# A change to a kernel

A Trainium2 kernel in raw Bass for eight cores. Each change is traced through the code before it is run; then its result is given, and at the end why.

## The inputs

From the reference program:

~~~python
kernel_name = 'mk_seq_preln_d1_jaxref_r8_7c46b5'
~~~

The reference program's inputs, by name, type and shape, before any split over the cores:

~~~text
L0_attn_x: float32 [1, 2048, 128]
L0_attn_Wq: float32 [128, 128]
L0_attn_Wkv: float32 [256, 128]
L0_attn_Wo: float32 [128, 128]
L0_ffn_w_gate: float32 [352, 128]
L0_ffn_w_up: float32 [352, 128]
L0_ffn_w_down: float32 [128, 352]
~~~

## The kernel

This version passes the check below. Parts that the changes do not touch are left out, as marked.

~~~python
from contextlib import ExitStack
import concourse.bass as bass
from concourse import mybir
F32 = mybir.dt.float32
BF16 = mybir.dt.bfloat16
I32 = mybir.dt.int32
U32 = mybir.dt.uint32
ALU = mybir.AluOpType
ACT = mybir.ActivationFunctionType
AX_X = mybir.AxisListType.X
P = 128
CORES = 8
N, D = 2048, 128
HEADS, DH = 16, 8
PAIRS = HEADS // 2
INNER = 352
BLOCK = 16
LN_EPS = 1e-5
DEN_EPS = 1e-8
MASKED = -3.0e38
CHUNK = 512
TILES = CHUNK // P
CHUNKS = N // CHUNK
KEY_TILES = N // P
OWN = N // CORES
SEGS = OWN // P
SUB = P // CORES
SUBS = OWN // SUB
GROUP = 2 * SUB
STRIP = GROUP * CORES
GROUPS = P // GROUP
QUAD = 4
QUADS = HEADS // QUAD
PARTS_MAX = 4
Q_PARTS = (0, 0, 1, 1, 0, 2)
K_PARTS = (0, 1, 0, 1, 2, 0)
PRODUCTS = len(Q_PARTS)
MAX_ROW = 2 * DH * PRODUCTS
ONES_BY_VEC = 3
BANKS = 7
ACC_BANK = BANKS
P_RING = 12
HALF = INNER // 2
EXPONENT = 0x7F800000
ROUND_BASE = 1.5 * 2.0 ** 22
TIE_DOWN = 1.0 - 2.0 ** -22
W_ROWS = 88
W_TILES = 2 * INNER // W_ROWS
W_JOBS = W_TILES // 2
Q_STEPS = 9
WARM_UP = 40
WARM_STEP = 3
DOWN_ROWS = HALF // 2
DOWN_TILES = INNER // DOWN_ROWS
UNITS = [(s, g) for s in range(SEGS) for g in range(QUADS)]
SETUPS = ("q", *range(CHUNKS))
SPLIT_ON_VEC = ("q", 0, 1)
POOL_STEPS = (6, 7, 8)
ACT_LOADS = (1,)
POOL_SPREADS = (("q", 1), (0, 2), (0, 5), (1, 1), (2, 1), (2, 2))
def block_no(b):
    return SETUPS.index(b)
def block_tiles(b):
    return SEGS if b == "q" else TILES
def quant_engine(job, i):
    return "pool" if i in POOL_STEPS and not (job[0] in "xh" and job[1] == SEGS - 1) else "vec"
def spread_queue(b, r):
    return "pool" if (b, r) in POOL_SPREADS else "sync"
def score_banks(s):
    banks = []
    for r in range(GROUPS):
        keys = STRIP * (GROUPS * s + r + 1)
        for n in range(keys // CHUNK):
            banks.append([(r, n * CHUNK, CHUNK, (n + 1) * CHUNK == keys, n)])
    banks.append([(r, STRIP * (GROUPS * s + r), STRIP, True, PARTS_MAX - 1) for r in range(0, GROUPS, 2)])
    return sorted(banks, key=bank_chunk)
def bank_chunk(bank):
    return max((k0 + w - 1) // CHUNK for _, k0, w, _, _ in bank)
def prob_subs(s, kt):
    return range(max(s * SUBS // SEGS, kt), (s + 1) * SUBS // SEGS)
def prob_width(s, kt):
    return SUB * len(prob_subs(s, kt))
def key_tiles(s):
    return (s + 1) * KEY_TILES // SEGS
def on_diagonal(s, kt):
    return kt >= s * KEY_TILES // SEGS
ENGINES = ("pe", "act", "vec", "pool", "sp", "dma")
START = {"pe": 6.6, "act": 1.0, "vec": 4.3, "pool": 2.7, "sp": 0.7, "dma": 0.9}
LATENCY = 0.2
SAME_ENGINE = 0.1
LOAD_LATENCY = 2.2
DMA_LATENCY = 1.3
DMA_US = 0.6
POOL_DMA_US = 0.8
ISSUE_US = 0.42
SPREAD_US = 0.55
LOAD_US = {"q": 0.6, "w": 1.2, "wf": 2.4}
CHUNK_LOAD_US = 1.25
QUANT_US = (0.33, 0.08, 0.12, 0.25, 0.16, 0.16, 0.25, 0.25, 0.25)
JOBS = [("w", r) for r in range(W_JOBS)] + [("wd", r) for r in range(2)]
JOBS += [(name, m, half) for name in "xh" for m in range(SEGS) for half in range(2)]
STAGES = {
    "load_w": (("act", ISSUE_US), ("dma", LOAD_US["w"])), "load_wf": (("sp", 2 * ISSUE_US), ("dma", LOAD_US["wf"])),
    "warm": (("pe", 0.165),), "qp_zero": (("pool", 1.85),), "ones": (("act", 5.6),),
    "counts": (("pool", 0.25),), "ln_rstd": (("pool", 1.2),),
    "proj_v": (("pe", 0.87), ("act", 0.5)), "part_1": (("act", 0.52),), "part_2": (("act", 0.52),),
    "max": (("vec", 0.1), ("pool", 0.9)), "max_T": (("pe", 0.25), ("act", 0.55)),
    "acc": (("act", 0.2),), "out_T": (("pe", 0.11), ("vec", 0.5)), "attn_T": (("pe", 0.11), ("act", 0.2)),
    "out_proj": (("pe", 0.22), ("vec", 0.2)), "f_stats": (("vec", 0.4),), "f_rstd": (("pool", 1.2),),
    "f_norm": (("vec", 0.26),), "f_T": (("pe", 0.11), ("act", 0.2)), "gate_up": (("pe", 0.6), ("act", 0.25), ("vec", 0.55)),
    "h_T": (("pe", 0.22), ("act", 0.28)), "down_0": (("pe", 0.43),), "down": (("pe", 0.43), ("vec", 0.2), ("sp", DMA_US)),
    "w_T": (("pe", 0.45), ("act", 0.4)), "wd_T": (("pe", 0.43), ("act", 0.5)),
}
SHARED_USERS = {"x_T", "proj", "proj_v", "max_T", "out_T", "attn_T", "out_proj", "f_T", "gate_up", "h_T", "down_0", "down",
                "w_T", "wd_T"}
NO_BANK = {"pv", "warm", "down"}
IN_ORDER = {"load", "counts", "ln_stats", "ln_rstd", "ln_norm", "proj", "rest_1", "part_2", "part_3", "max"}
BANK_SHARE = {"score": 2, "prob": 5}
def spreads(b, queue=None):
    which = Q_PARTS if b == "q" else K_PARTS
    return [(r, part) for r, part in enumerate(which) if queue in (None, spread_queue(b, r))]
def whole_in_bank(b):
    return b in SPLIT_ON_VEC[1:]
def stages(step):
    kind, *a = step
    if kind == "score":
        u, j = a
        bank = score_banks(UNITS[u][0])[j]
        return ("pe", 0.215 + 0.107 * sum(diag for *_, diag, _ in bank)), ("vec", 0.65)
    if kind in ("prob", "pv"):
        u, kt = a
        n = prob_width(UNITS[u][0], kt)
        if kind == "pv":
            return ("pe", 0.01 + n * 0.00167),
        return ("pe", 0.01 + 4 * n / 2400 + 0.04 * on_diagonal(UNITS[u][0], kt)), ("act", 0.08 + 4 * n / 1200)
    if kind == "quant":
        job, i = a
        by = quant_engine(job, i)
        width = {"x": 0.25, "h": 0.72, "w": 1.0, "wd": 0.72}[job[0]]
        return (by, (0.06 + QUANT_US[i] * width) * (1 if by == "vec" else 2.6)),
    if kind == "load":
        return ("act" if a[0] in ACT_LOADS else "sp", ISSUE_US), ("dma", LOAD_US.get(a[0], CHUNK_LOAD_US))
    if kind == "spread":
        return (("sp", DMA_US) if spread_queue(*a) == "sync" else ("pool", POOL_DMA_US)), ("dma", SPREAD_US)
    if kind in ("ln_stats", "ln_norm"):
        return ("vec", 0.12 + 0.28 * block_tiles(a[0]) if kind == "ln_stats" else 0.26 * block_tiles(a[0])),
    if kind == "x_T":
        return ("pe", 0.11 * block_tiles(a[0])), ("act", 0.05 + 0.11 * block_tiles(a[0]))
    if kind == "proj":
        if a[0] == "q":
            return ("pe", 0.43), ("vec", 0.6)
        return ("pe", 0.86), ("act", 0.48 if whole_in_bank(a[0]) else 0.96)
    if kind in ("rest_1", "part_3"):
        return ("vec" if a[0] in SPLIT_ON_VEC else "pool", 0.6 if a[0] in SPLIT_ON_VEC else 1.25),
    return STAGES[kind]
def drained_by(step):
    if step[0] == "proj" and whole_in_bank(step[1]):
        return ("rest_1", step[1]), "vec"
    if step[0] in ("score", "out_T", "out_proj", "gate_up", "down") or step == ("proj", "q"):
        return step, "vec"
    return step, "act"
def needs(step, eng):
    kind, *a = step
    def after(*before, extra=0.0, by=None):
        return [(before, by or stages(before)[-1][0], extra)]
    if kind == "load" and a[0] in ACT_LOADS and eng == "act":
        return after("load_w", by="act")
    if kind == "ones":
        return [need for c in ACT_LOADS for need in after("load", c, by="act")]
    if kind == "load_wf" and eng == "sp":
        return after("load", CHUNKS - 1, by="sp")
    if kind == "ln_stats":
        return after("load", a[0], extra=LOAD_LATENCY) + (after("ln_norm", SETUPS[block_no(a[0]) - 2])
                                                         if block_no(a[0]) >= 2 else [])
    if kind == "proj_v" and eng == "act":
        return after("part_2", a[0])
    if kind == "proj" and a[0] == "q" and eng == "pe":
        return after("x_T", "q") + after("load_w", extra=LOAD_LATENCY)
    if kind == "counts" and a[0] == 0:
        return after("load_w", extra=LOAD_LATENCY)
    if kind == "spread" and eng != "dma":
        b, r = a
        part = (Q_PARTS if b == "q" else K_PARTS)[r]
        first = ("part_1" if b == "q" else "proj", b)
        part_there = [(first, "act", 0.0)] if part == 0 else after(("part_2", "part_3")[part - 1], b)
        return part_there + (after("qp_zero") if b == "q" else [])
    if kind == "score" and eng == "pe":
        blocks = ["q", bank_chunk(score_banks(UNITS[a[0]][0])[a[1]])]
        return after("ones") + [need for b in blocks for r, _ in spreads(b) for need in after("spread", b, r, extra=DMA_LATENCY)]
    if kind == "max" and eng == "vec":
        return [need for j in range(len(score_banks(UNITS[a[0]][0]))) for need in after("score", a[0], j)]
    if kind == "prob":
        u, kt = a
        if eng == "pe":
            return after("max_T", u)
        i = PROBS.index((u, kt))
        return after("pv", *PROBS[i - P_RING]) if i >= P_RING else []
    if kind == "pv":
        u, kt = a
        c = kt // TILES
        return (after("prob", u, kt) + after("proj_v", c) + after("counts", c) +
                (after("acc", u - 1) if kt == 0 and u > 0 else []))
    if kind == "acc":
        return after("pv", a[0], key_tiles(UNITS[a[0]][0]) - 1) + ([(("out_T", a[0] - 1), "pe", 0.0)] if a[0] > 0 else [])
    if kind == "attn_T" and eng == "pe":
        return [need for g in range(QUADS) for need in after("out_T", UNITS.index((a[0], g)))]
    if kind == "quant":
        job, i = a
        if i > 0:
            return after("quant", job, i - 1, extra=SAME_ENGINE)
        if job[0] in "xh":
            return after("f_norm", job[1]) if job[0] == "x" else after("gate_up", *job[1:])
        return after("load_wf", extra=LOAD_LATENCY)
    if eng == "pe" and kind in ("f_T", "h_T", "w_T", "wd_T"):
        jobs = {"f_T": [("x", *a, half) for half in range(2)], "h_T": [("h", *a)],
                "w_T": [("w", r) for r in range(W_JOBS)], "wd_T": [("wd", r) for r in range(2)]}[kind]
        return [need for job in jobs for need in after("quant", job, Q_STEPS - 1)]
    if kind == "gate_up" and eng == "pe":
        return after("f_T", a[0]) + after("w_T", 0) + after("w_T", 1)
    if kind == "down_0":
        return after("h_T", a[0], 0) + after("wd_T")
    if kind == "down" and eng == "pe":
        return after("h_T", a[0], 1) + after("down_0", a[0])
    if kind == "warm":
        return {"start": [], "x": after("out_proj", SEGS - 1), "h": after("gate_up", SEGS - 1, 0)}[a[0]]
    chain = {"ln_rstd": "ln_stats", "ln_norm": "ln_rstd", "x_T": "ln_norm", "proj": "x_T", "proj_v": "x_T", "part_1": "proj",
             "part_2": "rest_1", "part_3": "part_2", "out_T": "acc", "out_proj": "attn_T", "f_stats": "out_proj",
             "f_rstd": "f_stats", "f_norm": "f_rstd", "max_T": "max"}
    if kind == "rest_1":
        return [(("part_1" if a[0] == "q" else "proj", a[0]), "act", 0.0)]
    if kind in chain and eng == stages(step)[0][0]:
        return after(chain[kind], *a)
    return []
WARM_STEPS = [(where, i) for where, count in (("start", 44), ("x", 26), ("h", 26)) for i in range(count)]
PROBS = [(u, kt) for u, (s, _) in enumerate(UNITS) for kt in range(key_tiles(s))]
def all_steps():
    steps = [(kind, b) for kind in ("load", "ln_stats", "ln_rstd", "ln_norm", "x_T", "proj", "rest_1", "part_2", "part_3")
             for b in SETUPS]
    steps += [(kind, c) for kind in ("counts", "proj_v") for c in range(CHUNKS)]
    steps += [("warm", *w) for w in WARM_STEPS]
    steps += [("qp_zero",), ("ones",), ("load_w",), ("load_wf",), ("part_1", "q"), ("w_T", 0), ("w_T", 1), ("wd_T",)]
    steps += [("spread", b, r) for part in range(3) for b in SETUPS for r, p in spreads(b) if p == part]
    steps += [("score", u, j) for u, (s, _) in enumerate(UNITS) for j in range(len(score_banks(s)))]
    steps += [(kind, *p) for kind in ("prob", "pv") for p in PROBS]
    steps += [(kind, u) for kind in ("max", "max_T", "acc", "out_T") for u in range(len(UNITS))]
    steps += [("quant", job, i) for job in JOBS for i in range(Q_STEPS)]
    steps += [(kind, m) for kind in ("attn_T", "out_proj", "f_stats", "f_rstd", "f_norm", "f_T", "down_0", "down")
              for m in range(SEGS)]
    return steps + [(kind, m, half) for kind in ("gate_up", "h_T") for m in range(SEGS) for half in range(2)]
URGENT = -100.0
URGENT_PATIENCE = 0.6
PATIENCE = {"pe": 0.13, "act": 0.58, "vec": 0.03, "pool": 0.19, "sp": 0.07, "dma": 0.0}
RANK = {"score": -5.81, "max": -20.66, "ffn": 6.82, "weights": 41.99, "setup": (-15.0, -14.0, -13.0, -12.0, -11.0), "proj_v": 5.9,
        "pv_lag": -0.43}
def rank(step):
    kind, *a = step
    if kind == "score":
        u, j = a
        return u + RANK["score"] + j / 100
    if kind in ("max", "max_T"):
        return a[0] + RANK["max"]
    if kind in ("prob", "pv"):
        return a[0] + a[1] / key_tiles(UNITS[a[0]][0]) - (RANK["pv_lag"] if kind == "pv" else 0)
    if kind in ("acc", "out_T"):
        return a[0] - 2.0
    if kind == "quant":
        job, i = a
        if job[0] in ("w", "wd"):
            return RANK["weights"] + 0.01 * JOBS.index(job)
        return RANK["ffn"] if job[1] < SEGS - 1 else URGENT + 0.1 * job[2]
    if kind in ("w_T", "wd_T", "load_wf"):
        return RANK["weights"]
    if step == ("f_norm", SEGS - 1):
        return URGENT - 1
    if kind in ("attn_T", "out_proj", "f_stats", "f_rstd", "f_norm", "f_T", "gate_up", "h_T", "down_0", "down"):
        return RANK["ffn"] if a[0] < SEGS - 1 else URGENT
    if kind == "warm":
        return 1000.0
    if kind in ("load_w", "qp_zero", "ones"):
        return RANK["setup"][0] - 1.0
    if kind in ("proj_v", "counts"):
        return RANK["setup"][block_no(a[0])] + RANK["proj_v"]
    return RANK["setup"][block_no(a[0])]
def make_orders():
    steps = all_steps()
    tasks = [(step, eng) for step in steps for eng, _ in stages(step)]
    time_of = {(step, eng): us for step in steps for eng, us in stages(step)}
    before, followers = {}, {task: [] for task in tasks}
    for step in steps:
        engines = [eng for eng, _ in stages(step)]
        for i, eng in enumerate(engines):
            need = [((s, e), extra + LATENCY * (e != eng)) for s, e, extra in needs(step, eng)]
            if i > 0:
                need.append(((step, engines[i - 1]), LATENCY))
            before[step, eng] = need
    fixed = [[("prob", *p) for p in PROBS], [("pv", *p) for p in PROBS]]
    for kind in IN_ORDER:
        fixed.append([s for s in steps if s[0] == kind])
    for chain in fixed:
        for s, t in zip(chain, chain[1:]):
            for eng, _ in stages(t):
                if (s, eng) in time_of:
                    before[t, eng].append(((s, eng), 0.0))
    for task, need in before.items():
        for t, _ in need:
            followers[t].append(task)
    left = {task: len(need) for task, need in before.items()}
    open_tasks = {eng: [] for eng in ENGINES}
    ends, clock = {}, dict(START)
    orders = {eng: [] for eng in ENGINES}
    free_at, holder = [0.0] * BANKS, [None] * BANKS
    frees, bank_of, held_before, in_use = {}, {}, {}, dict.fromkeys(BANK_SHARE, 0)
    to_reduce = []
    def release(task):
        ready = max([ends[t] + extra for t, extra in before[task]], default=0.0)
        open_tasks[task[1]].append((ready, task[0]))
    for task in tasks:
        if not left[task]:
            release(task)
    while any(open_tasks.values()):
        best = None
        for eng in ENGINES:
            choices = []
            for ready, step in open_tasks[eng]:
                kind = step[0]
                if eng == "pe" and kind not in NO_BANK:
                    free = [t for t in free_at if t is not None]
                    if not free or in_use.get(kind, -1) >= BANK_SHARE.get(kind, 0):
                        continue
                    ready = max(ready, min(free))
                elif eng == "vec" and kind == "score" and step != to_reduce[0]:
                    continue
                choices.append((max(ready, clock[eng]), rank(step), ready, step))
            if choices:
                soon = min(choices)[0] + PATIENCE[eng]
                choices = [c for c in choices if c[0] <= soon + URGENT_PATIENCE * (c[1] < URGENT)]
                start, _, _, step = min(choices, key=lambda c: (c[1], c[2]))
                if best is None or start < best[0]:
                    best = start, eng, step
        start, eng, step = best
        open_tasks[eng] = [o for o in open_tasks[eng] if o[1] != step]
        task = step, eng
        orders[eng].append(step)
        ends[task] = clock[eng] = start + time_of[task]
        if eng == "pe" and step[0] not in NO_BANK:
            bank = min((t, b) for b, t in enumerate(free_at) if t is not None)[1]
            user = ("down", step[1]) if step[0] == "down_0" else step
            bank_of[step] = bank_of[user] = bank
            if holder[bank]:
                held_before[step] = holder[bank]
            holder[bank], free_at[bank] = user, None
            frees[drained_by(user)] = user
            if step[0] in BANK_SHARE:
                in_use[step[0]] += 1
            if step[0] == "score":
                to_reduce.append(step)
        if task in frees:
            user = frees[task]
            free_at[bank_of[user]] = ends[task] + LATENCY
            if user[0] in BANK_SHARE:
                in_use[user[0]] -= 1
            if user[0] == "score":
                to_reduce.pop(0)
        for t in followers[task]:
            left[t] -= 1
            if not left[t]:
                release(t)
    return orders, bank_of, held_before
def bass_preln_attention_fp4_ffn(nc, x_keys, x_own, w_attn, w_gate_up, w_down, out):
    orders, bank_of, held_before = make_orders()
    def numbers(eng, *kinds):
        return {s: i for i, s in enumerate(s for s in orders[eng] if s[0] in kinds)}
# ... lines 373 to 385 left out
    with ExitStack() as ctx:
        def sb(name, shape, dt):
            return ctx.enter_context(nc.sbuf_tensor(name, shape, dt))
        def sem(name):
            return ctx.enter_context(nc.semaphore(name))
        QP = sb("QP", [P, PAIRS, 2, OWN], BF16)
        KP = sb("KP", [P, PAIRS, N], BF16)
# ... lines 393 to 440 left out
        ps = ctx.enter_context(nc.psum_tensor("ps", [P, 8, CHUNK], F32))
# ... lines 442 to 454 left out
        shared_filled = sem("shared_filled")
# ... lines 456 to 464 left out
        pv_done, acc_drained = sem("pv_done"), sem("acc_drained")
# ... lines 466 to 471 left out
        def filled(step):
            return shared_no[step] + 1
        def wait_drained(eng, step):
            if step[0] == "score":
                eng.wait_ge(score_reduced, score_no[step] + 1)
            elif step[0] == "prob":
                eng.wait_ge(prob_done, prob_no[step] + 1)
            else:
                by, n = drain_no[step]
                eng.wait_ge(shared_drained[by], n)
        def wait_quant(eng, job, i=Q_STEPS - 1):
            by, n = step_done[job, i]
            eng.wait_ge(quant_done[by], n)
        def wait_spread(eng, b):
            eng.wait_ge(qk_spread[b], 16 * len(spreads(b, "sync")))
            if spreads(b, "pool"):
                eng.wait_ge(qk_spread_2[b], 16 * len(spreads(b, "pool")))
        def tiles_until(b):
            return sum(block_tiles(k) for k in SETUPS[:block_no(b) + 1])
        def blocks(ap):
            return ap.rearrange("p (b k) -> p b k", k=BLOCK)
# ... lines 493 to 505 left out
        def split_by(b):
            return "vec" if b in SPLIT_ON_VEC else "pool"
        def split_count(b):
            return sum(split_by(k) == split_by(b) for k in SETUPS[:block_no(b) + 1])
# ... lines 510 to 525 left out
        def wait_rest(eng, b):
            if whole_in_bank(b):
                wait_drained(eng, ("proj", b))
            else:
                same = [k for k in SETUPS if split_by(k) == split_by(b) and not whole_in_bank(k)]
                eng.wait_ge(rest_done[split_by(b)], same.index(b) + 1)
        def wait_part(eng, b, part):
            if b == "q":
                eng.wait_ge(qp_cleared, 1)
            if part < 2:
                eng.wait_ge((part1_done, part2_done)[part], block_no(b) + 1)
            else:
                eng.wait_ge(part3_done[split_by(b)], split_count(b))
        def spread_to(b):
            if b == "q":
                return QP[:].rearrange("p a h i -> p a (h i)"), Q_PARTS
            return KP[:, :, b * CHUNK:(b + 1) * CHUNK], K_PARTS
        def quantise(eng, unit, job, i):
            data, a, m, (amax, scale, inv), rows, nb = quant_views(job)
            def per_block(ap):
                return ap.unsqueeze(2).broadcast_to([rows, nb, BLOCK])
# ... lines 547 to 555 left out
            if i == 0:
                ins = unit.tensor_reduce(amax, blocks(data), AX_X, ALU.max, apply_absolute_value=True)
            elif i == 1:
                ins = unit.tensor_scalar(scale, amax, 1.0 / 6.0, 1e-12, ALU.mult, ALU.max)
# ... lines 560 to 602 left out
            def link(ins):
                chain[0] += 1
                ins.then_inc(pool_chain, 1)
                return chain[0]
# ... lines 607 to 674 left out
        def _(act):
            for step in orders["act"]:
# ... lines 677 to 708 left out
                elif kind == "proj":
# ... lines 710 to 713 left out
                    nc.scalar.copy(parts[:, slot, 0], ps[:, bank]).then_inc(part1_done, 1)
                    if not whole_in_bank(b):
                        nc.scalar.copy(qk_rest[:, slot], ps[:, bank]).then_inc(shared_drained["act"], 1)
                elif kind == "gate_up":
# ... lines 718 to 745 left out
                            ps[MAX_ROW:MAX_ROW + 3, bank].rearrange("p (r h i) -> p r h i", r=GROUPS, i=GROUP))
                    elif kind == "attn_T":
                        last = nc.scalar.copy(attn_T[:, a[0]], src[:, 0:P])
                    elif kind == "f_T":
                        last = nc.scalar.copy(fxq_T[:, a[0]], src[:, 0:P])
                    elif kind == "w_T":
                        last = nc.scalar.copy(wgu_T[:, a[0] * INNER:(a[0] + 1) * INNER], src[:, 0:INNER])
                    else:
                        dst = hq_T[:, a[0], 2 * a[1]:2 * a[1] + 2] if kind == "h_T" else wd_T[:]
                        tiles = 2 if kind == "h_T" else DOWN_TILES
                        last = nc.scalar.copy(dst, ps[0:DOWN_ROWS, bank, 0:tiles * P].rearrange("p (j i) -> p j i", i=P))
                    last.then_inc(shared_drained["act"], 1)
        @block.vector
        def _(vec):
            nc.vector.memset(ps[:, ACC_BANK, 0:P], 0.0).then_inc(acc_cleared, 1)
            half_rows = P // 2
            for head in range(2):
                for col in range(2):
                    nc.vector.memset(head_scale[head * half_rows:(head + 1) * half_rows, col:col + 1],
                                     DH ** -0.5 if head == col else 0.0).then_inc(scale_set, 1)
            for pairs in (slice(0, 1), slice(1, ONES_BY_VEC)):
                nc.vector.memset(KP[MAX_ROW:P, pairs].bitcast(U32), 0x3F803F80).then_inc(ones_set, 1)
            nc.vector.memset(part_max[:], MASKED).then_inc(maxima_cleared, 1)
            for step in orders["vec"]:
                kind, *a = step
                if kind == "score":
                    u, j = a
                    i = score_no[step]
                    bank = score_banks(UNITS[u][0])[j]
                    r, _, w, _, slot = bank[0]
                    vec.wait_ge(score_filled, i + 1)
                    if i == 0:
                        vec.wait_ge(maxima_cleared, 1)
                    filled_bank = ps[:, bank_of[step]]
                    if len(bank) == 1:
                        ins = nc.vector.tensor_reduce(part_max[:, u, r, slot:slot + 1], filled_bank, AX_X, ALU.max)
                    else:
                        ins = nc.vector.tensor_reduce(part_max[:, u, 0:GROUPS:2, slot],
                                                      filled_bank.rearrange("p (a w) -> p a w", w=w), AX_X, ALU.max)
                    ins.then_inc(score_reduced, 1)
                elif kind == "max":
                    u = a[0]
                    vec.wait_ge(score_reduced, last_score[u])
                    nc.vector.tensor_reduce(neg_max[:, u], part_max[:, u], AX_X, ALU.max, negate=True).then_inc(neg_max_done, 1)
                elif kind == "ln_stats":
                    b = a[0]
                    n, until = block_no(b), tiles_until(b)
                    if b == "q":
                        vec.wait_ge(xq_loaded, 16)
                    else:
                        vec.wait_ge(x_loaded[b], 16)
                    tokens = x_q if b == "q" else x_sb[:, b]
                    for t in range(block_tiles(b)):
                        nc.vector.bn_stats(stats[:, n, t], tokens[:, t]).then_inc(stats_done, 1)
                    vec.wait_ge(stats_done, until)
                    for t in range(block_tiles(b)):
                        nc.vector.bn_aggr(mean_var[:, n, t], stats[:, n, t]).then_inc(means_done, 1)
                elif kind == "ln_norm":
                    b = a[0]
                    n = block_no(b)
                    vec.wait_ge(rstd_done, n + 1)
                    tokens = x_q if b == "q" else x_sb[:, b]
                    for t in range(block_tiles(b)):
                        nc.vector.tensor_scalar(xn[:, n, t], tokens[:, t], mean_var[:, n, t, 0:1], rstd[:, n, t:t + 1],
                                                ALU.subtract, ALU.mult).then_inc(xn_done, 1)
                elif kind == "proj":
                    bank = bank_of[step]
                    vec.wait_ge(shared_filled, filled(step))
                    vec.wait_ge(scale_set, 4)
                    nc.vector.tensor_tensor(qk_rest[:, 0].rearrange("p (h i) -> p h i", h=2),
                                            ps[:, bank, 0:OWN].unsqueeze(1).broadcast_to([P, 2, OWN]),
                                            head_scale[:].unsqueeze(2).broadcast_to([P, 2, OWN]),
                                            ALU.mult).then_inc(shared_drained["vec"], 1)
                elif kind in ("rest_1", "part_3"):
                    split(vec, nc.vector, step)
                elif kind == "out_T":
                    u = a[0]
                    s, g = UNITS[u]
                    bank = bank_of[step]
                    vec.wait_ge(shared_filled, filled(step))
                    heads = ps[:, bank, 0:P].rearrange("p (h r) -> p h r", h=QUAD)
                    nc.vector.tensor_scalar(den[:, u], heads[:, :, DH], DEN_EPS, None, ALU.add).then_inc(den_done, 1)
                    vec.wait_ge(den_done, u + 1)
                    nc.vector.reciprocal(rden[:, u], den[:, u]).then_inc(rden_done, 1)
                    vec.wait_ge(rden_done, u + 1)
                    nc.vector.tensor_tensor(
                        attn[:, s, g * QUAD * DH:(g + 1) * QUAD * DH].rearrange("p (h d) -> p h d", d=DH),
                        heads[:, :, 0:DH], rden[:, u].unsqueeze(2).broadcast_to([P, QUAD, DH]),
                        ALU.mult).then_inc(shared_drained["vec"], 1)
                elif kind == "out_proj":
                    m = a[0]
                    bank = bank_of[step]
                    vec.wait_ge(shared_filled, filled(step))
                    nc.vector.tensor_tensor(x1[:, m], ps[:, bank, 0:D], x_q[:, m], ALU.add).then_inc(shared_drained["vec"], 1)
                elif kind == "f_stats":
                    m = a[0]
                    wait_drained(vec, ("out_proj", m))
                    nc.vector.bn_stats(f_stats[:, m], x1[:, m]).then_inc(f_stats_done, 1)
                    vec.wait_ge(f_stats_done, m + 1)
                    nc.vector.bn_aggr(f_mean_var[:, m], f_stats[:, m]).then_inc(f_means_done, 1)
                elif kind == "f_norm":
                    m = a[0]
                    vec.wait_ge(f_rstd_done, m + 1)
                    nc.vector.tensor_scalar(fx[:, m], x1[:, m], f_mean_var[:, m, 0:1], f_rstd[:, m:m + 1],
                                            ALU.subtract, ALU.mult).then_inc(f_norm_done, 1)
                elif kind == "quant":
                    quantise(vec, nc.vector, *a)
                elif kind == "gate_up":
                    m, half = a
                    bank = bank_of[step]
                    cols = slice(half * HALF, (half + 1) * HALF)
                    vec.wait_ge(tanh_done, tanh_no[step] + 1)
                    nc.vector.scalar_tensor_tensor(out=th[:, m, cols], in0=th[:, m, cols], scalar=1.0,
                                                   in1=ps[:, bank, 0:HALF], op0=ALU.add, op1=ALU.mult).then_inc(silu_done, 1)
                    vec.wait_ge(silu_done, silu_no[step] + 1)
                    nc.vector.scalar_tensor_tensor(out=hg[:, m, cols], in0=th[:, m, cols], scalar=0.5,
                                                   in1=ps[:, bank, HALF:INNER], op0=ALU.mult,
                                                   op1=ALU.mult).then_inc(shared_drained["vec"], 1)
                elif kind == "down":
                    m = a[0]
                    bank = bank_of[step]
                    vec.wait_ge(shared_filled, filled(step))
                    nc.vector.tensor_tensor(y_sb[:, m], ps[:, bank, 0:D], x1[:, m], ALU.add).then_inc(shared_drained["vec"], 1)
        @block.tensor
        def _(pe):
            def take(step):
                if step in held_before:
                    wait_drained(pe, held_before[step])
                return bank_of[step]
            pe.wait_ge(idents_ready, 1)
            def idle(products):
                for _ in range(products):
                    pe.matmul(ps[:, ACC_BANK, P:2 * P], ident_b[:], ident_b[:], start=True, stop=True, skip_group_check=True)
            pe.wait_ge(acc_cleared, 1)
            idle(WARM_UP)
            chunks_seen = set()
            for step in orders["pe"]:
                kind, *a = step
                if kind == "score":
                    u, j = a
                    s, g = UNITS[u]
                    i = score_no[step]
                    banks = score_banks(s)[j]
                    if i == 0:
                        wait_spread(pe, "q")
                        pe.wait_ge(qp_cleared, 1)
                        pe.wait_ge(consts_ready, 2)
                        pe.wait_ge(ones_set, 2)
                        pe.wait_ge(ones_copied, 1)
                    for c in range(bank_chunk(banks) + 1):
                        if c not in chunks_seen:
                            chunks_seen.add(c)
                            wait_spread(pe, c)
                    slot = take(step)
                    col = 0
                    for r, k0, w, diagonal, _ in banks:
                        sub = 2 * (GROUPS * s + r)
                        for h in range(QUAD):
                            k, head = divmod(h, 2)
                            mm = pe.matmul(ps[GROUP * h:GROUP * (h + 1), slot, col:col + w], QP[:, 2 * g + k, head, sub * SUB:(sub + 2) * SUB],
                                           KP[:, 2 * g + k, k0:k0 + w], start=(col == 0), stop=True, skip_group_check=True)
                        col += w
                        if diagonal:
                            for h in range(QUAD):
                                mm = pe.matmul(ps[GROUP * h:GROUP * (h + 1), slot, col - STRIP:col], ident_b[:, 0:GROUP],
                                               strip_mask[:], start=False, stop=True, skip_group_check=True)
                    mm.then_inc(score_filled, 1)
                elif kind == "prob":
                    u, kt = a
                    s, g = UNITS[u]
                    subs, w = prob_subs(s, kt), 2 * prob_width(s, kt)
                    if kt == 0:
                        wait_drained(pe, ("max_T", u))
                    tile = ps[:, take(step), 0:2 * w]
                    for k in range(2):
                        for c in range(0, P, GROUP):
                            mm = pe.matmul(tile[c:c + GROUP, k * w:(k + 1) * w], KP[:, 2 * g + k, kt * P + c:kt * P + c + GROUP],
                                           QP[:, 2 * g + k, :, subs.start * SUB:subs.stop * SUB],
                                           start=(k == 0), stop=True, skip_group_check=True)
                    if on_diagonal(s, kt):
                        for c in range(0, P, GROUP):
                            mm = pe.matmul(tile[c:c + GROUP].rearrange("p (h i) -> p h i", h=QUAD)[:, :, 0:SUB],
                                           ident_b[:, c:c + GROUP], prob_mask[:].rearrange("p (h i) -> p h i", h=QUAD),
                                           start=False, stop=True, skip_group_check=True)
                    mm.then_inc(prob_filled, 1)
                elif kind == "pv":
                    u, kt = a
                    s, g = UNITS[u]
                    i, n = prob_no["prob", u, kt], prob_width(s, kt)
                    pe.wait_ge(prob_done, i + 1)
                    if g == 0 and kt % TILES == 0:
                        wait_drained(pe, ("proj_v", kt // TILES))
                        pe.wait_ge(v_counted, kt // TILES + 1)
                    if kt == 0 and u == 0:
                        pe.wait_ge(acc_cleared, 1)
                    elif kt == 0:
                        pe.wait_ge(acc_drained, u)
                    for h in range(QUAD):
                        mm = pe.matmul(ps[GROUP * h:GROUP * h + DH + 1, ACC_BANK, P - n:P], V1[:, kt, g * QUAD + h, :],
                                       probs[:, i % P_RING, h * n:(h + 1) * n], start=(kt == 0),
                                       stop=(kt == key_tiles(s) - 1), skip_group_check=True)
                    mm.then_inc(pv_done, 1)
                elif kind == "warm":
                    idle(WARM_STEP)
                elif kind in SHARED_USERS:
                    b = take(step)
                    bank = ps[:, b]
                    if kind == "x_T":
                        for t in range(block_tiles(a[0])):
                            pe.wait_ge(xn_done, tiles_until(a[0]) - block_tiles(a[0]) + t + 1)
                            mm = pe.transpose(bank[:, t * P:(t + 1) * P], xn[:, block_no(a[0]), t], ident[:])
                    elif kind == "proj":
                        n, w = block_no(a[0]), block_tiles(a[0]) * P
                        wait_drained(pe, ("x_T", a[0]))
                        if a[0] == "q":
                            pe.wait_ge(w_loaded, 16)
                        mm = pe.matmul(bank[:, 0:w], wq if a[0] == "q" else wk, xn_T[:, n, 0:w], start=True, stop=True)
                    elif kind == "proj_v":
                        n = block_no(a[0])
                        for t in range(TILES):
                            mm = pe.matmul(bank[:, t * P:(t + 1) * P], xn_T[:, n, t * P:(t + 1) * P], wv,
                                           start=True, stop=True)
                    elif kind == "max_T":
                        pe.wait_ge(neg_parts_done, a[0] + 1)
                        for r in range(GROUPS):
                            mm = pe.matmul(ps[MAX_ROW:MAX_ROW + 3, b, r * P:(r + 1) * P], neg_parts[:, a[0], :, r],
                                           ident_b[:], start=True, stop=True, skip_group_check=True)
                    elif kind == "out_T":
                        pe.wait_ge(acc_drained, a[0] + 1)
                        mm = pe.transpose(bank[:, 0:P], acc_sb[:], ident[:])
                    elif kind == "attn_T":
                        for g in range(QUADS):
                            wait_drained(pe, ("out_T", UNITS.index((a[0], g))))
                        mm = pe.transpose(bank[:, 0:P], attn[:, a[0]], ident[:])
                    elif kind == "out_proj":
                        wait_drained(pe, ("attn_T", a[0]))
                        mm = pe.matmul(bank[:, 0:D], attn_T[:, a[0]], wo, start=True, stop=True)
                    elif kind == "f_T":
                        for half in range(2):
                            wait_quant(pe, ("x", a[0], half))
                        mm = pe.transpose(bank[:, 0:P], fx[:, a[0]], ident[:])
                    elif kind == "gate_up":
                        m, half = a
                        wait_drained(pe, ("f_T", m))
                        if (m, half) == (0, 0):
                            wait_drained(pe, ("w_T", 0))
                            wait_drained(pe, ("w_T", 1))
                        for k in range(2):
                            w0 = k * INNER + half * HALF
                            mm = pe.matmul(bank[:, k * HALF:(k + 1) * HALF], fxq_T[:, m], wgu_T[:, w0:w0 + HALF],
                                           start=True, stop=True)
                    elif kind == "h_T":
                        m, half = a
                        wait_quant(pe, ("h", m, half))
                        for j in range(2):
                            k0 = (2 * half + j) * DOWN_ROWS
                            mm = pe.transpose(ps[0:DOWN_ROWS, b, j * P:(j + 1) * P], hg[:, m, k0:k0 + DOWN_ROWS], ident[:])
                    elif kind in ("down_0", "down"):
                        m, half = a[0], int(kind == "down")
                        wait_drained(pe, ("h_T", m, half))
                        if kind == "down_0" and m == 0:
                            wait_drained(pe, ("wd_T",))
                        for j in range(2 * half, 2 * half + 2):
                            mm = pe.matmul(bank[:, 0:D], hq_T[:, m, j], wd_T[:, j], start=(j == 0), stop=(j == DOWN_TILES - 1))
                    elif kind == "w_T":
                        half = W_TILES // 2
                        for r in range(W_JOBS):
                            wait_quant(pe, ("w", r))
                        for r in range(half):
                            mm = pe.transpose(bank[:, r * W_ROWS:(r + 1) * W_ROWS], wgu_in[:, a[0] * half + r],
                                              ident[0:W_ROWS, 0:W_ROWS])
                    else:
                        for r in range(2):
                            wait_quant(pe, ("wd", r))
                        for j in range(DOWN_TILES):
                            mm = pe.transpose(ps[0:DOWN_ROWS, b, j * P:(j + 1) * P],
                                              wd_in[:, j * DOWN_ROWS:(j + 1) * DOWN_ROWS], ident[:])
                    mm.then_inc(shared_filled, 1)
def kernel(L0_attn_x, L0_attn_Wq, L0_attn_Wkv, L0_attn_Wo, L0_ffn_w_gate, L0_ffn_w_up, L0_ffn_w_down):
    import numpy as np
    import concourse.bacc as bacc
    from concourse import mybir as mb
    from concourse.bass_utils import run_bass_kernel_spmd
    def by_input(w):
        return np.ascontiguousarray(np.asarray(w).T)
    def pairs_last(w):
        return np.ascontiguousarray(np.asarray(w).reshape(PAIRS, 2, DH, D).transpose(3, 1, 2, 0).reshape(D, D))
    def by_partition(tiles):
        return np.ascontiguousarray(np.swapaxes(tiles, -3, -2))
    x = np.asarray(L0_attn_x).reshape(N, D)
    wkv = np.asarray(L0_attn_Wkv)
    w_attn = [pairs_last(L0_attn_Wq), pairs_last(wkv[:D]), by_input(wkv[D:]), by_input(L0_attn_Wo)]
    in_maps = []
    for core in range(CORES):
        copies = CORES - 1 - core
        counts = (np.arange(P) >= copies).astype(np.float32).reshape(P, 1)
        in_maps.append({
            "x_keys": by_partition(np.concatenate([np.repeat(x[0:1], copies, axis=0), x[:N - copies]]).reshape(CHUNKS, TILES, P, D)),
            "x_own": by_partition(x[core::CORES].reshape(SEGS, P, D)),
            "w_attn": np.concatenate([*w_attn, counts], axis=1),
            "w_gate_up": by_partition(np.concatenate([np.asarray(L0_ffn_w_gate), np.asarray(L0_ffn_w_up)]).reshape(W_TILES, W_ROWS, D)),
            "w_down": np.ascontiguousarray(L0_ffn_w_down),
        })
    nc = bacc.Bacc("TRN2", target_bir_lowering=False, num_devices=1)
    args = [nc.dram_tensor(n, a.shape, mb.dt.from_np(a.dtype), kind="ExternalInput").ap() for n, a in in_maps[0].items()]
    out = nc.dram_tensor("out", (OWN, D), mb.dt.float32, kind="ExternalOutput").ap()
    bass_preln_attention_fp4_ffn(nc, *args, out)
    res = run_bass_kernel_spmd(nc, in_maps, core_ids=list(range(CORES)))
    return np.stack([res.results[core]["out"] for core in range(CORES)], axis=1).reshape(1, N, D)
~~~

## The check

Each version is built for the chip and then run in the instruction-level simulator with its race detector on. The run must end, and the outputs must be finite and agree with the reference within bounds. A version can fail by a data race, a semaphore race, a deadlock, NaN or inf, wrong values, a read of memory that it has not written, or a refusal by the build. The simulator fills memory that was never written with NaN and refuses most reads of bytes that still belong to an earlier tile. The race detector takes semaphore waits and drains, with what follows from them, as order. Queue order serves between TensorE's matmuls and transposes, except in the row-tile case below; on another engine it does not order a compute instruction's write after an earlier compute instruction's read, whatever the distance. It also counts as data races, when nothing orders them, two engines on one PSUM bank and 32-partition quadrant, reads included; two matmuls from different row tiles of one tiling mode into one bank and quadrant; and two Pool instructions in which different Q7 cores both read or both write the same 16 partitions, the cores being counted from each operand's start partition. A wait on an engine's compute instruction covers its earlier compute instructions. Most reads of SBUF or PSUM bytes last written under another tensor's name are refused, padding included.

## Change 1, to the kernel above

~~~diff
--- before.py
+++ after.py
@@ -231,7 +231,7 @@
     if kind in chain and eng == stages(step)[0][0]:
         return after(chain[kind], *a)
     return []
-WARM_STEPS = [(where, i) for where, count in (("start", 44), ("x", 26), ("h", 26)) for i in range(count)]
+WARM_STEPS = [(where, i) for where, count in (("start", 64), ("x", 26), ("h", 26)) for i in range(count)]
 PROBS = [(u, kt) for u, (s, _) in enumerate(UNITS) for kt in range(key_tiles(s))]
 def all_steps():
     steps = [(kind, b) for kind in ("load", "ln_stats", "ln_rstd", "ln_norm", "x_T", "proj", "rest_1", "part_2", "part_3")
~~~

### Trace

1. The diff has one hunk. In `WARM_STEPS` the count for "start" goes from 44 to 64. The tuples ("warm", "start", i) now run to i = 63. Each emits `idle(WARM_STEP)` on the tensor queue: three matmuls into `ps[:, ACC_BANK, P:2 * P]`. No semaphore, shape or SBUF tensor is named in the hunk. Indirectly, `make_orders()` sees 20 more PE tasks of 0.165 us, so `orders`, `bank_of` and `held_before` may change.

2. Count of the added work. Start warm-up goes from 44*3 = 132 matmuls to 64*3 = 192; the total of warm steps goes from 96 to 116, so 348 matmuls besides the 40 of `idle(WARM_UP)`. Twenty tasks add 20*0.165 = 3.3 us of modelled PE time. All matmuls are unrolled; no counter is sized by them.

3. Can a warm matmul damage a live sum in bank 7? It writes columns 128 to 255 with `start=True`. `pv` writes `ps[GROUP * h:GROUP * h + DH + 1, ACC_BANK, P - n:P]`, columns 0 to 127 of the same bank. The Trainium skill's PSUM page states that a first matmul clears the has_written bits of the whole 2 KiB bank on the quadrants written, data untouched. A warm between pv kt = 0 and a later kt of one unit would make the later pv overwrite instead of add. So the position of each warm against the pv run decides.

4. When may "start" warms be chosen? `needs` gives `"start": []`, so all 64 are open from the outset. `rank` gives 1000.0. The chooser takes, among tasks ready within `PATIENCE["pe"]` = 0.13 us of the earliest start, the lowest rank. Hence warms fill every PE gap longer than 0.13 us until they run out. PE starts at 6.6; the first loads end near 0.7+0.42+0.6, plus 2.2 latency, then ln_stats, rstd and norm follow, so gaps exist early.

5. Do 64 warms run out before the first pv? With 44, the gaps filled are 44*0.165 = 7.26 us, from 6.6 to about 13.9 if contiguous. With 64 it is 10.56 us, to about 17.2 plus real PE work between. The first pv needs prob (0,0), which needs `max_T` 0, which needs every score of unit 0, `max` on vec and pool (0.9), and `proj_v` 0 with `counts` 0.

6. Time of that chain. Unit 0 has s = 0 and keys up to STRIP*4 = 1024 if GROUP = 32 and STRIP = 256, GROUPS = 4. Its banks: r=1 gives 1, r=2 gives 1, r=3 gives 2, plus one strip bank: 5 score banks, reaching chunk 1. Before these: q load at about 1.7, ln_stats at 4.3 to 5, rstd 1.2, norm 0.52, x_T, proj with vec 0.6, part_1 0.52, rest_1 0.6, part_2 0.52, part_3 0.6, spread 0.6+0.55+1.3. That runs to roughly 14 for q. Chunks 0 and 1 share vec, act and pool, and each has six spreads on a serial DMA stage of 0.55; 18 spreads take 9.9 us, starting near 11, giving about 20 to 22. Then 5 reductions of 0.65, max 1.0, max_T 0.8 and prob: first pv near 26 or later.

7. PE work before then: x_T and proj of five blocks (0.22+0.43+4*(0.44+0.86) = 5.85), proj_v 0.87 apiece, five scores at most about 0.4. From 6.6 to 26 is about 19.4 us; known work is near 8 to 11, and the warms need 10.56. The two sums are close, so the margin is not settled here.

8. Correction to step 7: later score units also compete (rank u - 5.81), and gaps after 20 would be less frequent. Leftover warms would still be taken at any PE gap, pv phase included, because nothing blocks them there. With 44, 7.26 us fits comfortably.

9. Would a late warm also race? `act` drains acc from bank 7 for `("acc", u)`; `pe.wait_ge(acc_drained, u)` guards the next pv, but `idle` has no wait. A warm after the last pv of a unit can therefore meet the acc read in the same bank and quadrants, unordered. The skill counts that as a collision. A warm inside a unit would instead lose sums.

10. Other orders: `held_before`, `filled` and drain counts are recomputed from the same schedule, so they stay matched. Warm is in `NO_BANK` and takes no bank. Deadlock is not indicated, since all orders come from one simulated timeline.

11. Weighing: the riskiest access is `idle` in bank 7 during the pv phase. On the estimates the first pv comes near 26, with room near 8 to 11 us for 10.56 us of warms, and early gaps from 6.6 on are nearly all idle. The start warms probably end just before, so a pass is somewhat likelier; otherwise wrong values or a bank conflict with the acc read would follow.

Verdict before the run: it passes the check (chance of passing: 62 in 100).

### Result

The version failed with a data race.

~~~text
PsumBankConflict: PSUM bank conflict (core 0): Activation READ(ps) and the earlier PE WRITE(ps) both use PSUM bank 7, partitions 0-31, and nothing orders them: the earlier instruction is PE instruction #1049 and engine Activation is only synchronized with PE instructions through #1036.
Prior Instruction I-2478 :  PE Matmult out=[dt.float32@ps_set+3712:[[4096, 128], [1, 128]]] in=[dt.bfloat16@ident_b_set:[[128, 128], [1, 128]], dt.bfloat16@ident_b_set:[[128, 128], [1, 128]]] start_tensor_calc=True stop_tensor_calc=True tile_size=(128, 128) tile_position=(0, 0) 
Current Instruction I-476 : ACT TensorCopy wait:S[shared_filled]>=21 out=[dt.float32@acc_sb_set:[[128, 128], [1, 128]]] in=[dt.float32@ps_set+3584:[[4096, 128], [1, 128]]]  update:S[acc_drained]++1
~~~

## Trying a fix

Step 9 found it: PE #1049 is a leftover start warm (`tile_size=(128, 128)`, offset 3712, bank 7), behind the last `pv` that the Activation read at 3584 covers, through #1036. All 64 must precede the first `pv`; gating it in `needs` also protects sums inside a unit.

~~~diff
--- before.py
+++ after.py
@@ -200,5 +200,6 @@
         c = kt // TILES
         return (after("prob", u, kt) + after("proj_v", c) + after("counts", c) +
-                (after("acc", u - 1) if kt == 0 and u > 0 else []))
+                (after("acc", u - 1) if kt == 0 and u > 0 else []) +
+                ([need for w in WARM_STEPS if w[0] == "start" for need in after("warm", *w)] if (u, kt) == (0, 0) else []))
     if kind == "acc":
         return after("pv", a[0], key_tiles(UNITS[a[0]][0]) - 1) + ([(("out_T", a[0] - 1), "pe", 0.0)] if a[0] > 0 else [])
~~~

The `pv` chain is fixed in order, so every `pv` and `acc` now follows all 64 start warms in PE order; the x and h warms already follow the last `out_proj`. Start warms need nothing and take no bank, so the full ring of 12 probs cannot close a cycle. The later first `pv` reshuffles `orders` and `bank_of`, whose waits are derived from them; a wait in a left-out line that only fits the old order is the remaining risk. Chance of passing: 90 in 100.

The patched version passed the check.

The pass confirms that all 64 start warms can precede the first `pv`; the patched version was not run on a chip. It is a cure by order, with the added warms kept. It gives up start warms filling PE gaps beside the `pv` run, and delays the first `pv` until they end. Reading #1036 as the last `pv` rests on Activation's left-out `acc` lines. The try's "All 64 must precede the first `pv`" is stricter than the rule: a start warm between two units is also safe if it comes after PE has waited on `acc_drained` for the earlier unit and before the next unit's first `pv`.

## Why change 1 failed

The deciding rule is in the message and in the Trainium skill's PSUM page: TensorE writing a bank and quadrant while ScalarE reads it raises `PSUM_COLLISION`, with wrong read data, even at disjoint columns. Before the change only the place of the start warms in `orders["pe"]` kept them clear of the copies; no line enforced it. A chip would be harmed if the two overlap in time.

The trace in hindsight. Step 9 reached the mechanism: "`idle` has no wait. A warm after the last pv of a unit can therefore meet the acc read". Step 11 then set it aside with "The start warms probably end just before". That rested on step 7, which compared about 19.4 us with 8 to 11 of work plus 10.56 of warms, a sum of 18.6 to 21.6 that straddles the room available and supports no pass. Step 6's first pv "near 26" was a rough sum, not a run of `make_orders()`. Step 4 also shows that warms yield to any ready ranked work, and nothing in the failing version made them end before a `pv`.

Step 8 wrote no sum for "fits comfortably", but step 7's figures with 7.26 of warms give 15.3 to 18.3 against 19.4, and the kernel with 44 did pass. Step 6's count for unit 0 is right: keys up to 1024 and 5 score banks. Step 3's second fault, a warm between two pv of a unit clearing bits, is not shown by any run; the patched version excludes it for start warms, since all of them now precede the first pv.

To carry over. When filler matmuls with `start=True` write a PSUM bank and quadrant that another engine drains and only the schedule keeps them apart, adding more of them needs each filler shown either to lie outside every span from a group's first accumulation to the end of its copy, because it precedes the first accumulation or because it follows a wait for the copy, or to come after the group's last accumulation and be covered by the copy's own wait; an estimated margin of about zero does not show that.
